# A change to a kernel

A Trainium2 kernel in Tile. Each change is traced through the code before it is run; then its result is given, and at the end why.

## The inputs

The reference program's inputs, by name, type and shape:

~~~text
x: float32 [4, 1024, 256]
ctx_1024: float32 [4, 77, 256]
mask_BxSxS2_bk1: bool [4, 1024, 77]
L0_attn_Wq: float32 [256, 256]
L0_attn_bq: float32 [256]
L0_attn_Wk: float32 [256, 256]
L0_attn_bk: float32 [256]
L0_attn_Wv: float32 [256, 256]
L0_attn_bv: float32 [256]
L0_attn_Wo: float32 [256, 256]
L0_attn_bo: float32 [256]
L0_attn_W_cross: float32 [16, 16, 16]
L0_attn_shift_weights: float32 [16, 8]
L0_attn_gate: float32 [16]
L0_xattn_Wq: float32 [256, 256]
L0_xattn_Wk: float32 [256, 256]
L0_xattn_Wv: float32 [256, 256]
L0_xattn_Wo: float32 [256, 256]
L0_ffn_w_gate: int32 [768, 256]
L0_ffn_w_up: int32 [768, 256]
L0_ffn_w_down: int32 [256, 768]
~~~

## The kernel

This version passes the check below. Lines that stand in the diff are not repeated here, as marked.

~~~python
from contextlib import ExitStack
import concourse.bass as bass
import concourse.tile as tile
from concourse import mybir
from concourse.masks import make_identity
from concourse._compat import with_exitstack
F32 = mybir.dt.float32
F32R = mybir.dt.float32r
BF16 = mybir.dt.bfloat16
I32 = mybir.dt.int32
U8 = mybir.dt.uint8
AF = mybir.ActivationFunctionType
ALU = mybir.AluOpType
AX = mybir.AxisListType
PSUM = bass.MemoryType.PSUM
# ... lines 16 to 22 stand in the diff
    ctx: ExitStack,
    tc: tile.TileContext,
    x: bass.AP,
    enc: bass.AP,
    mask: bass.AP,
    Wq: bass.AP,
    bq: bass.AP,
    Wk: bass.AP,
    bk: bass.AP,
    Wv: bass.AP,
    bv: bass.AP,
    Wo: bass.AP,
    bo: bass.AP,
    W_cross: bass.AP,
    shift_weights: bass.AP,
    gate: bass.AP,
    xWq: bass.AP,
    xWk: bass.AP,
    xWv: bass.AP,
    xWo: bass.AP,
    w_gate: bass.AP,
    w_up: bass.AP,
    w_down: bass.AP,
    out: bass.AP,
):
    nc = tc.nc
    B, S, D = x.shape
    S2 = enc.shape[1]
    H = gate.shape[0]
    HD = D // H
    MS = shift_weights.shape[1]
    HID = w_gate.shape[0]
    NC = D // P
    NG = H // 4
    NHP = H // 2
    NT = S // P
    CH = 512
    NQ = S // CH
    QT = CH // P
    NH = HID // P
    HPC = P // HD
    NA = HPC // 2
    SCALE = HD ** (-0.5)
# ... lines 66 to 71 stand in the diff
    def pair():
        return pp.tile([P, 2, CH], F32, tag="pair", name="pair")
    def single():
# ... lines 75 to 105 stand in the diff
    nc.gpsimd.memset(blk, 1.0)
    for sgn, base in ((1, 0), (-1, HD - 1)):
        nc.gpsimd.affine_select(
            out=blk, in_=blk, compare_op=ALU.is_ge, fill=0.0, base=base,
            pattern=[[-HD * sgn, HPC]], channel_multiplier=sgn,
# ... lines 111 to 133 stand in the diff
    nc.scalar.dma_start(bv_b, bv.partition_broadcast(P))
    bqp = const.tile([P, NC], F32, name="bqp")
    bkp = const.tile([P, NC], F32, name="bkp")
    wqT = const.tile([P, NC, D], F32, name="wqT")
    wkT = const.tile([P, NC, D], F32, name="wkT")
    wvT = const.tile([P, NC, D], F32, name="wvT")
# ... lines 140 to 147 stand in the diff
    wdT = const.tile([P, NH, D], F32, name="wdT")
    xpool = ctx.enter_context(tc.tile_pool(name="xpool", bufs=2))
    def load_x(b):
        xt = xpool.tile([P, NT, D], F32, tag="x", name=f"x{b}")
        for n in range(NQ):
            nc.sync.dma_start(
                xt[:, n * QT : (n + 1) * QT, :],
                x[b, n * CH : (n + 1) * CH, :].rearrange("(t p) d -> p t d", p=P),
            )
        return xt
    x_next = load_x(0)
    stage_cm = tc.tile_pool(name="stage", bufs=1)
    stage = stage_cm.__enter__()
    def rows_in(src, n, dt, tag, eng):
# ... lines 162 to 167 stand in the diff
    wo_n = rows_in(Wo, NC, F32, "wo_n", nc.scalar)
    gt = stage.tile([P, NC], F32, name="gt")
    sw = stage.tile([P, NC, MS], F32, name="sw")
    wc = stage.tile([P, NC, HD], F32, name="wc")
    bqn = stage.tile([P, NC], F32, name="bqn")
    bkn = stage.tile([P, NC], F32, name="bkn")
    nc.scalar.dma_start(wc, W_cross.rearrange("(c h) f g -> (h f) c g", c=NC))
    with nc.allow_non_contiguous_dma(reason="small vectors, once"):
        nc.scalar.dma_start(bqn, bq.rearrange("(c p) -> p c", p=P))
        nc.sync.dma_start(bkn, bk.rearrange("(c p) -> p c", p=P))
        for c in range(NC):
            hs = slice(c * HPC, (c + 1) * HPC)
            nc.scalar.dma_start(
                gt[:, c : c + 1],
                gate[hs].unsqueeze(1).unsqueeze(2).to_broadcast([HPC, HD, 1]),
            )
            nc.sync.dma_start(
                sw[:, c, :],
                shift_weights[hs].unsqueeze(1).to_broadcast([HPC, HD, MS]),
            )
    gs = stage.tile([P, NC], F32, name="gs")
    nc.scalar.activation(gs, gt, AF.Sigmoid)
    g1 = stage.tile([P, NC], F32, name="g1")
    nc.vector.tensor_scalar(g1, gs, -1.0, 1.0, ALU.mult, ALU.add)
    bd = stage.tile([P, NC, P], F32, name="bd")
    for c in range(NC):
        mm = stage.tile([P, HPC, HD], F32, tag="mm", name="mm", bufs=2)
        for h in range(HPC):
            tz = stage.tile([P, HD, MS], F32, tag="tz", name="tz", bufs=2)
            nc.vector.tensor_copy(tz, sw[:, c, :].unsqueeze(1).to_broadcast([P, HD, MS]))
            nc.gpsimd.affine_select(
                out=tz, in_=tz, compare_op=ALU.is_equal, fill=0.0, base=-HD * h,
                pattern=[[-1, HD], [1, MS]], channel_multiplier=1,
            )
            nc.vector.tensor_reduce(mm[:, h, :], tz, AX.X, ALU.add)
        nc.vector.tensor_scalar(mm, mm, g1[:, c : c + 1], None, ALU.mult)
        wg_ = stage.tile([P, HD], F32, tag="wg_", name="wg_", bufs=2)
        nc.vector.tensor_scalar(wg_, wc[:, c, :], gs[:, c : c + 1], None, ALU.mult)
        nc.vector.tensor_tensor(
            mm, mm, wg_.unsqueeze(1).to_broadcast([P, HPC, HD]), ALU.add
        )
        nc.vector.tensor_scalar(mm, mm, SCALE, None, ALU.mult)
        nc.vector.tensor_tensor(
            mm, mm, blk.unsqueeze(2).to_broadcast([P, HPC, HD]), ALU.mult
        )
        nc.vector.tensor_copy(
            bd[:, c, :].rearrange("p (j f a) -> p j f a", j=2, f=HD),
            mm.rearrange("p (a j) f -> p j f a", j=2),
        )
    for ec in range(NC):
        t = single()
        for c in range(NC):
            nc.tensor.matmul(
                t[:, c * P : (c + 1) * P],
                wq_n[:, c, ec * P : (ec + 1) * P],
                bd[:, c, :],
                start=True, stop=True,
            )
        nc.vector.tensor_copy(wqT[:, ec, :], t[:, :D])
    t = single()
    for c in range(NC):
        nc.tensor.matmul(
            t[:, c : c + 1], bd[:, c, :], bqn[:, c : c + 1], start=True, stop=True
        )
    nc.vector.tensor_copy(bqp, t[:, :NC])
    t = single()
    nc.tensor.matmul(t[:, :NC], perm, bkn, start=True, stop=True)
    nc.vector.tensor_copy(bkp, t[:, :NC])
    def transposed(src, n, put):
        for fc in range(src.shape[2] // P):
            t = pair().rearrange("p a b -> p (a b)")
            for i in range(n):
                nc.tensor.transpose(
                    t[:, i * P : (i + 1) * P], src[:, i, fc * P : (fc + 1) * P], ident
                )
            put(fc, t[:, : n * P])
    def put_k(fc, t):
        for c in range(NC):
            nc.vector.tensor_copy(
                wkT[:, fc, c * P : (c + 1) * P].rearrange("p (j f a) -> p j f a", j=2, f=HD),
                t[:, c * P : (c + 1) * P].rearrange("p (a j f) -> p j f a", j=2, f=HD),
            )
    transposed(wk_n, NC, put_k)
    transposed(wv_n, NC, lambda fc, t: nc.vector.tensor_copy(wvT[:, fc, :], t))
    transposed(wo_n, NC, lambda fc, t: nc.vector.tensor_copy(woT[:, fc, :], t))
    stage_cm.__exit__(None, None, None)
    qk = ctx.enter_context(tc.tile_pool(name="qk", bufs=2))
    w4 = ctx.enter_context(tc.tile_pool(name="w4", bufs=4))
    wes = ctx.enter_context(tc.tile_pool(name="wes", bufs=6))
    wk2 = ctx.enter_context(tc.tile_pool(name="wk2", bufs=2))
    wk3 = ctx.enter_context(tc.tile_pool(name="wk3", bufs=2))
# ... lines 259 to 271 stand in the diff
        nc.sync.dma_start(en, enc.rearrange("b s d -> s b d"))
        enT = wes.tile([P, 2, CH], F32, tag="es", name="enT")[:, :, :SB]
        for c in range(NC):
            t = single()
            for b in range(B):
                nc.tensor.transpose(
                    t[:, b * S2 : (b + 1) * S2],
                    en[:, b, c * P : (c + 1) * P],
# ... lines 280 to 293 stand in the diff
            for c in range(NC):
                nc.tensor.matmul(
                    t[:S2, :D], enT[:, c, b * S2 : (b + 1) * S2], raw[1][:, c, :],
                    start=(c == 0), stop=(c == NC - 1),
                )
            nc.vector.tensor_copy(
                v2[:, b, : H * V1].rearrange("p (h w) -> p h w", w=V1)[:, :, 0:HD],
                t[:S2, :D].rearrange("p (h w) -> p h w", w=HD),
            )
        for w, wT in ((w_gate, wgT), (w_up, wuT), (w_down, wdT)):
            n_all, f = w.shape[0] // P, w.shape[1]
            step = max(1, 1024 // f)
            for n0 in range(0, n_all, step):
                n = min(step, n_all - n0)
                rows = w[n0 * P : (n0 + n) * P, :].rearrange("(n p) f -> p n f", p=P)
                wi = wide([P, n, f], "wi", I32)
                nc.sync.dma_start(wi, rows)
                wf = wide([P, n, f], "wf")
                nc.vector.tensor_scalar(wf, wi, 1.0 / 127.0, None, ALU.mult)
                transposed(
                    wf, n,
                    lambda fc, t, wT=wT, n0=n0, n=n: nc.vector.tensor_copy(
# ... lines 316 to 322 stand in the diff
            nc.vector.bn_stats(st[:, i, :], xt[:, n * QT + i, :])
            nc.vector.bn_aggr(mv[:, i, :], st[:, i, :])
        ve = small.tile([P, QT], F32, tag="ve", name="ve")
# ... lines 326 to 345 stand in the diff
        def rest(nat, g):
            t = single()
            for i in range(QT):
                nc.tensor.transpose(
                    t[:, i * P : (i + 1) * P], aS[:, i * P : (i + 1) * P], ident
                )
            tv = t.rearrange("p (i j w) -> p i j w", j=4, w=W)
            rd = small.tile([P, QT, 4], F32, tag="rd", name="rd")
            nc.vector.reciprocal(rd, tv[:, :, :, HD])
            nc.vector.tensor_tensor(
                nat[:, :, g * 4 * HD : (g + 1) * 4 * HD].rearrange(
                    "p i (j w) -> p i j w", w=HD
                ),
                tv[:, :, :, 0:HD],
                rd.unsqueeze(3).to_broadcast([P, QT, 4, HD]),
                ALU.mult,
# ... lines 362 to 375 stand in the diff
            for c in range(NC):
                nc.tensor.matmul(
                    t[:, i, :], aT[:, c, i * P : (i + 1) * P], w[:, c, :],
                    start=(c == 0), stop=(c == NC - 1),
# ... lines 380 to 403 stand in the diff
        for w, bias, order, name in (
# ... lines 405 to 417 stand in the diff
        for i in range(QT):
            for c in range(NC):
                nc.tensor.matmul(
                    t[:, i, :], xnT[:, c, i * P : (i + 1) * P], wvT[:, c, :],
                    start=(c == 0), stop=(c == NC - 1),
                )
        for i in range(QT):
            nc.vector.tensor_tensor(
                vs[:, i, : H * V1].rearrange("p (h w) -> p h w", w=V1)[:, :, 0:HD],
                t[:, i, :].rearrange("p (h w) -> p h w", w=HD),
                bv_b.rearrange("p (h w) -> p h w", w=HD),
                ALU.add,
            )
        xs = xt[:, n * QT : (n + 1) * QT, :]
        nc.gpsimd.tensor_tensor(
            xs, xs, bo_b.unsqueeze(1).to_broadcast([P, QT, D]), ALU.add
        )
        return (*got, vs)
    def self_attention(xt):
        qkv = [project(xt, n) for n in range(NQ)]
        steps = [(n, g) for n in range(NQ) for g in range(NG)]
        shifts = {}
        def maxima(n, g):
            q = qkv[n][0]
            nk = n + 1
            mt = small.tile([P, QT, 2, 2, nk], F32, tag="mt", name="mt")
            for i in range(QT):
                for kc in range(nk):
                    k = qkv[kc][1]
                    w = CH if kc < n else (i + 1) * P
                    for p in range(2):
                        hp = 2 * g + p
                        t = pair()
                        for j in range(2):
                            r = slice(64 * j, 64 * j + 64)
                            nc.tensor.matmul(
                                t[:, j, :w], q[r, hp, i * P : (i + 1) * P], k[r, hp, :w],
# ... lines 455 to 467 stand in the diff
            dst = mpad.rearrange("q i (j r) -> q (i j) r", j=2)[:, :, 0:4].rearrange(
                "q m (p d) -> q m p d", d=2
            )
            sh = [P, QT * 2, 2, 2]
            if nk == 1:
                nc.vector.tensor_copy(dst, mv[:, :, :, 0].unsqueeze(3).to_broadcast(sh))
            else:
                nc.vector.tensor_tensor(
                    dst, mv[:, :, :, 0].unsqueeze(3).to_broadcast(sh),
                    mv[:, :, :, 1].unsqueeze(3).to_broadcast(sh), ALU.max,
                )
            yield
            t = single()
            for i in range(QT):
# ... lines 482 to 488 stand in the diff
            shifts[n, g] = ms
            yield
        def all_maxima():
            for n, g in steps:
                yield from maxima(n, g)
        ahead = all_maxima()
        lag = []
        tails = []
        def pull(count):
            for _ in range(count):
                next(ahead, None)
        def weigh_older(keep):
            while len(lag) > keep:
                lag.pop(0)()
        def advance():
            for tail in list(tails):
                if next(tail, tails) is tails:
                    tails.remove(tail)
        def tail(acc, n, g, nat):
            rest = normalise(acc[0])
            yield
            rest(nat, g)
            if g == NG - 1:
                yield
                yield from out_proj(nat, woT, xt, n)
        def attend(n, g, nat):
            q = qkv[n][0]
            ms = shifts.pop((n, g))
            acc = []
            nk = (n + 1) * QT
            for kb in range(nk):
                kc, ki = divmod(kb, QT)
                k, vs = qkv[kc][1], qkv[kc][2]
                lo = max(kb - n * QT, 0) * P
                both = []
                for p in range(2):
                    hp = 2 * g + p
                    t = pair()
                    for j in range(2):
                        r = slice(64 * j, 64 * j + 64)
                        nc.tensor.matmul(
                            t[:, j, lo:], k[r, hp, ki * P : (ki + 1) * P], q[r, hp, lo:],
                            start=True, stop=False,
                        )
                    for j in range(2):
                        r = slice(64 * j, 64 * j + 64)
                        nc.tensor.matmul(
# ... lines 536 to 548 stand in the diff
                pull(1)
                def weigh(kb=kb, ki=ki, lo=lo, both=both, vs=vs):
                    if not acc:
                        acc.append(single())
                    for jj in range(4):
                        h = 4 * g + jj
                        nc.tensor.matmul(
                            acc[0][W * jj : W * (jj + 1), lo:],
                            vs[:, ki, V1 * h : V1 * h + W], both[jj // 2][:, jj % 2, lo:],
                            start=(kb == 0), stop=(kb == nk - 1),
                        )
                lag.append(weigh)
                weigh_older(1)
                advance()
                pull(1)
            pull(2)
            tails.append(tail(acc, n, g, nat))
        pull(2 * 4 + 2)
        nat = None
        for n, g in steps:
            if g == 0:
                nat = wide([P, QT, D], "nat")
            while (n, g) not in shifts:
                pull(1)
            attend(n, g, nat)
# ... lines 574 to 582 stand in the diff
                nc.tensor.matmul(
# ... lines 584 to 639 stand in the diff
        for hc in range(NH):
            if hc % 2 == 0:
                hT.append(wes.tile([P, 2, CH], F32, tag="es", name="hT"))
            t = pair()
            for k, w in enumerate((wgT, wuT)):
                for c in range(NC):
                    nc.tensor.matmul(
                        t[:, k, :], w[:, c, hc * P : (hc + 1) * P], xnT[:, c, :],
                        start=(c == 0), stop=(c == NC - 1),
                    )
            h = hT[hc // 2][:, hc % 2, :]
            nc.scalar.activation(h, t[:, 0, :], AF.Silu)
            nc.vector.tensor_tensor(h, h, t[:, 1, :], ALU.mult)
        t = pair().rearrange("p a (i d) -> p (a i) d", d=D)
        for i in range(QT):
            for hc in range(NH):
                nc.tensor.matmul(
                    t[:, i, :], hT[hc // 2][:, hc % 2, i * P : (i + 1) * P], wdT[:, hc, :],
                    start=(hc == 0), stop=(hc == NH - 1),
                )
        xs = xt[:, n * QT : (n + 1) * QT, :]
        nc.vector.tensor_tensor(xs, t, xs, ALU.add)
        nc.sync.dma_start(
            out[b, n * CH : (n + 1) * CH, :].rearrange("(t p) d -> p t d", p=P), xs
# ... lines 664 to 684 stand in the diff
    "x", "ctx_1024", "mask_BxSxS2_bk1",
    "L0_attn_Wq", "L0_attn_bq", "L0_attn_Wk", "L0_attn_bk", "L0_attn_Wv", "L0_attn_bv",
    "L0_attn_Wo", "L0_attn_bo", "L0_attn_W_cross", "L0_attn_shift_weights", "L0_attn_gate",
    "L0_xattn_Wq", "L0_xattn_Wk", "L0_xattn_Wv", "L0_xattn_Wo",
    "L0_ffn_w_gate", "L0_ffn_w_up", "L0_ffn_w_down",
]
_OUT = ((4, 1024, 256), "float32")
def kernel(**inputs):
    import numpy as _np
    import concourse.bacc as _bacc
    import concourse.tile as _tile
    from concourse import mybir as _mybir
    from concourse.bass_utils import run_bass_kernel_spmd as _run
    nc = _bacc.Bacc("TRN2", target_bir_lowering=False, num_devices=1)
    arrays, args = {}, []
    for name in _INS:
        a = _np.ascontiguousarray(inputs[name])
        arrays[f"in_{name}_dram"] = a
        args.append(nc.dram_tensor(f"in_{name}_dram", a.shape, _mybir.dt.from_np(a.dtype), kind="ExternalInput").ap())
    shape, dtype = _OUT
    args.append(nc.dram_tensor("out_dram", shape, _mybir.dt.from_np(_np.dtype(dtype)), kind="ExternalOutput").ap())
    with _tile.TileContext(nc) as tc:
        tile_decoder_layer(tc, *args)
    r = _run(nc, [arrays], core_ids=[0])
    return r.results[0]["out_dram"]
~~~

## The check

Each version is built for the chip and then run in the instruction-level simulator with its race detector on. The run must end, and the outputs must be finite and agree with the reference within bounds. A version can fail by a data race, a semaphore race, a deadlock, NaN or inf, wrong values, a read of memory that it has not written, or a refusal by the build. The simulator fills memory that was never written with NaN and refuses most reads of bytes that still belong to an earlier tile. Tile gives a tile its slot at its first write; tiles of one tag take their slots in the order in which the code first writes them, while other ready work may be reordered; a deadlock over slots is found when the kernel is built.

## Change 1, to the kernel above

~~~diff
--- before.py
+++ after.py
@@ -16,7 +16,7 @@
 ENG = mybir.EngineType
 P = 128
 CAUSAL = -1.0e30
-NEG = -1000000000.0
+OFF = 2.0**100
 EPS = 1e-05
 @with_exitstack
 def tile_decoder_layer(
@@ -66,6 +66,9 @@
     W = 32
     V1 = HD + 1
     SB = B * S2
+    S2P = S2 + S2 % 2
+    MA = 48
+    MB = S2 - MA
     const = ctx.enter_context(tc.tile_pool(name="const", bufs=1))
     pp = ctx.enter_context(tc.tile_pool(name="pp", bufs=3, space=PSUM))
     ps = ctx.enter_context(tc.tile_pool(name="ps", bufs=2, space=PSUM))
@@ -75,31 +78,23 @@
         return ps.tile([P, CH], F32, tag="single", name="single")
     ident = const.tile([P, P], F32, name="ident")
     make_identity(nc, ident)
-    perm = const.tile([P, P], F32, name="perm")
-    nc.vector.tensor_copy(
-        perm.rearrange("p (j f a) -> p j f a", j=2, f=HD),
-        ident.rearrange("p (a j f) -> p j f a", j=2, f=HD),
-    )
-    id2 = const.tile([P, 2, P], BF16, name="id2")
-    cm_qk = const.tile([P, 2, P], BF16, name="cm_qk")
-    cm_kq = const.tile([P, 2, P], BF16, name="cm_kq")
-    for half in range(2):
-        for r in range(2):
-            rows = slice(64 * r, 64 * r + 64)
-            nc.gpsimd.memset(id2[rows, half], 1.0)
-            nc.gpsimd.affine_select(
-                out=id2[rows, half], in_=id2[rows, half], compare_op=ALU.is_equal,
-                fill=0.0, base=64 * half, pattern=[[-1, P]], channel_multiplier=1,
-            )
-            for m, sgn in ((cm_qk, 1), (cm_kq, -1)):
-                nc.gpsimd.memset(m[rows, half], 0.0)
-                nc.gpsimd.affine_select(
-                    out=m[rows, half], in_=m[rows, half], compare_op=ALU.is_ge,
-                    fill=CAUSAL, base=64 * half * sgn, pattern=[[-sgn, P]],
-                    channel_multiplier=sgn,
-                )
-    neg_c = const.tile([P, 1], F32, name="neg_c")
-    nc.vector.memset(neg_c, NEG)
+    idb = const.tile([P, P], BF16, name="idb")
+    nc.vector.tensor_copy(idb, ident)
+    cm_qk = const.tile([P, P], BF16, name="cm_qk")
+    cm_kq = const.tile([P, P], BF16, name="cm_kq")
+    for m, sgn in ((cm_qk, 1), (cm_kq, -1)):
+        nc.gpsimd.memset(m, 0.0)
+        nc.gpsimd.affine_select(
+            out=m, in_=m, compare_op=ALU.is_ge, fill=CAUSAL, base=0, pattern=[[-sgn, P]],
+            channel_multiplier=sgn,
+        )
+    def add_rows(t, m):
+        for turn in range(2):
+            for j in range(2):
+                r = slice(64 * (j ^ turn), 64 * (j ^ turn) + 64)
+                nc.tensor.matmul(
+                    t(j), idb[r, :], m(r), start=False, stop=True, skip_group_check=True
+                )
     mhalf = const.tile([P, NT], F32, name="mhalf")
     nc.vector.memset(mhalf, -0.5)
     blk = const.tile([P, HPC], F32, name="blk")
@@ -111,23 +106,12 @@
         )
     mpad = const.tile([P, QT, P], F32, name="mpad")
     nc.gpsimd.memset(mpad, 0.0)
+    xpad = const.tile([P, QT, P], F32, name="xpad")
     odd = const.tile([P, 1], F32, name="odd")
     nc.gpsimd.memset(odd, 0.0)
-    sel_f = const.tile([P, 2, P], F32, name="sel_f")
-    nc.gpsimd.memset(sel_f, 0.0)
-    for p in range(2):
-        for j in range(2):
-            for d, v in ((0, 1.0), (1, -1.0)):
-                nc.gpsimd.affine_select(
-                    out=sel_f[:, p], in_=sel_f[:, p], compare_op=ALU.not_equal, fill=v,
-                    base=-(64 * j + 2 * p + d), pattern=[[0, P]], channel_multiplier=1,
-                )
-            nc.gpsimd.affine_select(
-                out=odd, in_=odd, compare_op=ALU.not_equal, fill=1.0,
-                base=-(64 * j + 2 * p + 1), pattern=[[0, 1]], channel_multiplier=1,
-            )
-    sel = const.tile([P, 2, P], F32R, name="sel")
-    nc.vector.tensor_copy(sel, sel_f)
+    sel = const.tile([P, NHP, P], F32R, name="sel")
+    selB = const.tile([P, P], F32R, name="selB")
+    k2s = const.tile([P, NHP * S2P + P - S2P], F32R, name="k2s")
     bo_b = const.tile([P, D], F32, name="bo_b")
     nc.scalar.dma_start(bo_b, bo.partition_broadcast(P))
     bv_b = const.tile([P, D], F32, name="bv_b")
@@ -140,8 +124,6 @@
     woT = const.tile([P, NC, D], F32, name="woT")
     xwq = const.tile([P, NC, D], F32, name="xwq")
     xwo = const.tile([P, NC, D], F32, name="xwo")
-    k2T = const.tile([P, NC, SB], F32, name="k2T")
-    k2d = const.tile([P, NC, HPC, S2], F32, name="k2d")
     v2 = const.tile([S2, B, H * V1 + W - V1], F32, name="v2")
     wgT = const.tile([P, NC, HID], F32, name="wgT")
     wuT = const.tile([P, NC, HID], F32, name="wuT")
@@ -162,6 +144,38 @@
         t = stage.tile([P, n, src.shape[1]], dt, tag=tag, name=tag)
         eng.dma_start(t, src.rearrange("(n p) f -> p n f", p=P))
         return t
+    sel_f = stage.tile([P, NHP, P], F32, name="sel_f")
+    nc.gpsimd.memset(sel_f, 0.0)
+    selB_f = stage.tile([P, P], F32, name="selB_f")
+    nc.gpsimd.memset(selB_f, 0.0)
+    for j in range(2):
+        for k in range(NHP):
+            nc.gpsimd.affine_select(
+                out=sel_f[:, k, :MA], in_=sel_f[:, k, :MA], compare_op=ALU.not_equal,
+                fill=1.0, base=-(64 * j + 2 * NHP), pattern=[[-1, MA]], channel_multiplier=1,
+            )
+            for d, v in ((0, 1.0), (1, -1.0)):
+                nc.gpsimd.affine_select(
+                    out=sel_f[:, k], in_=sel_f[:, k], compare_op=ALU.not_equal, fill=v,
+                    base=-(64 * j + 2 * k + d), pattern=[[0, P]], channel_multiplier=1,
+                )
+            nc.gpsimd.affine_select(
+                out=odd, in_=odd, compare_op=ALU.not_equal, fill=1.0,
+                base=-(64 * j + 2 * k + 1), pattern=[[0, 1]], channel_multiplier=1,
+            )
+        nc.gpsimd.affine_select(
+            out=selB_f[:, MA:S2], in_=selB_f[:, MA:S2], compare_op=ALU.not_equal, fill=1.0,
+            base=-64 * j, pattern=[[-1, MB]], channel_multiplier=1,
+        )
+    nc.vector.tensor_copy(sel, sel_f)
+    nc.vector.tensor_copy(selB, selB_f)
+    nc.vector.tensor_copy(k2s, sel_f[:, 0, 0:1].to_broadcast(k2s.shape))
+    nc.vector.tensor_scalar(k2s, k2s.bitcast(F32), 0.0, None, ALU.mult)
+    perm = stage.tile([P, P], F32, name="perm")
+    nc.vector.tensor_copy(
+        perm.rearrange("p (j f a) -> p j f a", j=2, f=HD),
+        ident.rearrange("p (a j f) -> p j f a", j=2, f=HD),
+    )
     wq_n = rows_in(Wq, NC, F32, "wq_n", nc.sync)
     wk_n = rows_in(Wk, NC, F32, "wk_n", nc.scalar)
     wv_n = rows_in(Wv, NC, F32, "wv_n", nc.sync)
@@ -259,13 +273,28 @@
     small = ctx.enter_context(tc.tile_pool(name="small", bufs=4))
     def wide(shape, name, dt=F32):
         return w4.tile(shape, dt, tag="w4", name=name)
+    dram = ctx.enter_context(
+        tc.tile_pool(name="dram", bufs=1, space=bass.MemoryType.DRAM)
+    )
+    k2_dram = dram.tile([2, P, NC, SB], F32, name="k2_dram")
+    def reorder(dst, src):
+        for c in range(NC):
+            for k in range(NC):
+                nc.gpsimd.tensor_copy(
+                    dst[:, c, k * P : (k + 1) * P].rearrange("p (j f a) -> p j f a", j=2, f=HD),
+                    src[:, c, k * P : (k + 1) * P].rearrange("p (a j f) -> p j f a", j=2, f=HD),
+                )
     def late_weights():
         raw = []
         for k, w in enumerate((xWk, xWv)):
             r = wide([P, NC, D], "raw")
             nc.sync.dma_start(r, w.rearrange("(n p) f -> p n f", p=P))
             raw.append(r)
-        nc.sync.dma_start(xwq, xWq.rearrange("(n p) f -> p n f", p=P))
+        r = wide([P, NC, D], "raw")
+        nc.sync.dma_start(r, xWq.rearrange("(n p) f -> p n f", p=P))
+        reorder(xwq, r)
+        xwk = wide([P, NC, D], "xwk")
+        reorder(xwk, raw[0])
         nc.sync.dma_start(xwo, xWo.rearrange("(n p) f -> p n f", p=P))
         en = wes.tile([P, 2, CH], F32, tag="es", name="en").rearrange("p a b -> p (a b)")
         en = en.rearrange("p (b d) -> p b d", d=D)[:S2, :B, :]
@@ -280,14 +309,21 @@
                     ident[:S2, :S2],
                 )
             nc.vector.tensor_copy(enT[:, c, :], t[:, :SB])
+        hi = wes.tile([P, 2, CH], F32R, tag="es", name="khi")[:, :, :SB]
+        lo = wes.tile([P, 2, CH], F32R, tag="es", name="klo")[:, :, :SB]
         for k in range(NC):
             t = single()
             for c in range(NC):
                 nc.tensor.matmul(
-                    t[:, :SB], raw[0][:, c, k * P : (k + 1) * P], enT[:, c, :],
-                    start=(c == 0), stop=(c == NC - 1),
-                )
-            nc.vector.tensor_copy(k2T[:, k, :], t[:, :SB])
+                    t[:, :SB],
+                    xwk[:, c, k * P : (k + 1) * P], enT[:, c, :], start=(c == 0), stop=(c == NC - 1),
+                )
+            nc.scalar.copy(hi[:, k, :], t[:, :SB])
+            nc.vector.tensor_tensor(
+                lo[:, k, :], t[:, :SB], hi[:, k, :].bitcast(F32), ALU.subtract
+            )
+        nc.sync.dma_start(k2_dram[0], hi.bitcast(F32))
+        nc.sync.dma_start(k2_dram[1], lo.bitcast(F32))
         nc.gpsimd.memset(v2, 1.0)
         for b in range(B):
             t = single()
@@ -316,7 +352,7 @@
                         wT[:, fc, n0 * P : (n0 + n) * P], t
                     ),
                 )
-    def layer_norm_T(xt, n):
+    def layer_norm(xt, n, keep=None):
         st = small.tile([P, QT, nc.vector.BN_STATS_DIM], F32, tag="st", name="st")
         mv = small.tile([P, QT, nc.vector.BN_AGGR_DIM], F32, tag="mv", name="mv")
         for i in range(QT):
@@ -326,20 +362,27 @@
         nc.vector.tensor_scalar(ve, mv[:, :, 1], EPS, None, ALU.add)
         rs = small.tile([P, QT], F32, tag="rs", name="rs")
         nc.gpsimd.tensor_tensor(rs, ve, mhalf[:, :QT], ALU.pow)
+        if keep is not None:
+            nc.gpsimd.tensor_tensor(rs, rs, keep, ALU.mult)
+        xn = wide([P, QT, D], "xn")
+        for i in range(QT):
+            nc.vector.tensor_scalar(
+                xn[:, i, :], xt[:, n * QT + i, :], mv[:, i, 0:1], rs[:, i : i + 1],
+                ALU.subtract, ALU.mult,
+            )
+        return xn
+    def transpose_rows(xn):
         t = pair()
         for i in range(QT):
-            xn = wk3.tile([P, D], F32, tag="xn", name="xn")
-            nc.vector.tensor_scalar(
-                xn, xt[:, n * QT + i, :], mv[:, i, 0:1], rs[:, i : i + 1],
-                ALU.subtract, ALU.mult,
-            )
             for c in range(NC):
                 nc.tensor.transpose(
-                    t[:, c, i * P : (i + 1) * P], xn[:, c * P : (c + 1) * P], ident
+                    t[:, c, i * P : (i + 1) * P], xn[:, i, c * P : (c + 1) * P], ident
                 )
         xnT = wide([P, NC, CH], "xnT")
         nc.scalar.copy(xnT, t)
         return xnT
+    def layer_norm_T(xt, n):
+        return transpose_rows(layer_norm(xt, n))
     def normalise(acc):
         aS = wk2.tile([P, CH], F32, tag="aS", name="aS")
         nc.scalar.copy(aS, acc)
@@ -362,14 +405,7 @@
             )
         return rest
     def out_proj(nat, w, xt, n):
-        t = pair()
-        for i in range(QT):
-            for c in range(NC):
-                nc.tensor.transpose(
-                    t[:, c, i * P : (i + 1) * P], nat[:, i, c * P : (c + 1) * P], ident
-                )
-        aT = wide([P, NC, CH], "aT")
-        nc.scalar.copy(aT, t)
+        aT = transpose_rows(nat)
         yield
         t = pair().rearrange("p a (i d) -> p (a i) d", d=D)
         for i in range(QT):
@@ -380,24 +416,21 @@
                 )
         xs = xt[:, n * QT : (n + 1) * QT, :]
         nc.vector.tensor_tensor(xs, t, xs, ALU.add)
-    def spread(t, bias, order, name):
-        y = wide([P, NC, CH], "y")
-        for c in range(NC):
-            nc.scalar.activation(y[:, c, :], t[:, c, :], AF.Identity, bias=bias[:, c : c + 1])
-        hi = wk2.tile([P, NC, CH], F32R, tag="hi", name="hi", bufs=1)
-        nc.vector.tensor_copy(hi, y)
-        lo = wk2.tile([P, NC, CH], F32R, tag="lo", name="lo", bufs=1)
-        nc.gpsimd.tensor_tensor(lo, y, hi.bitcast(F32), ALU.subtract)
-        o = qk.tile([P, NHP, CH], F32R, tag=name, name=name)
+    def spread(t, c, o, order, scale=1.0, bias=0.0):
+        hi = wk2.tile([P, CH], F32R, tag="hi", name="hi")
+        nc.scalar.activation(hi, t, AF.Identity, bias=bias, scale=scale)
+        lo = wk2.tile([P, CH], F32R, tag="lo", name="lo")
+        if scale == 1.0:
+            nc.vector.scalar_tensor_tensor(lo, t, bias, hi.bitcast(F32), ALU.add, ALU.subtract)
+        else:
+            nc.vector.scalar_tensor_tensor(lo, t, scale, hi.bitcast(F32), ALU.mult, ALU.subtract)
         for r, part in ((0, hi), (1, lo)):
-            for c in range(NC):
-                for k in [k for k in range(4) if order[k] == r]:
-                    for j in range(2):
-                        nc.sync.dma_start(
-                            o[64 * j + HD * k : 64 * j + HD * (k + 1), NA * c : NA * (c + 1), :].bitcast(F32),
-                            part[64 * j : 64 * (j + 1), c, :].bitcast(F32),
-                        )
-        return o
+            for k in [k for k in range(4) if order[k] == r]:
+                for j in range(2):
+                    nc.sync.dma_start(
+                        o[64 * j + HD * k : 64 * j + HD * (k + 1), NA * c : NA * (c + 1), :].bitcast(F32),
+                        part[64 * j : 64 * (j + 1), :].bitcast(F32),
+                    )
     def project(xt, n):
         xnT = layer_norm_T(xt, n)
         got = []
@@ -405,13 +438,15 @@
             (wqT, bqp, (0, 0, 1, 1), "q"), (wkT, bkp, (0, 1, 0, 1), "k"),
         ):
             t = pair()
+            o = qk.tile([P, NHP, CH], F32R, tag=name, name=name)
             for k in range(NC):
                 for c in range(NC):
                     nc.tensor.matmul(
                         t[:, k, :], w[:, c, k * P : (k + 1) * P], xnT[:, c, :],
                         start=(c == 0), stop=(c == NC - 1),
                     )
-            got.append(spread(t, bias, order, name))
+                spread(t[:, k, :], k, o, order, bias=bias[:, k : k + 1])
+            got.append(o)
         vs = qk.tile([P, QT, H * V1 + W - V1], F32, tag="v", name="vs")
         nc.gpsimd.memset(vs, 1.0)
         t = pair().rearrange("p a (i d) -> p (a i) d", d=D)
@@ -455,13 +490,7 @@
                                 start=True, stop=True,
                             )
                         if kc == n:
-                            for half in range(2):
-                                for j in range(2):
-                                    r = slice(64 * j, 64 * j + 64)
-                                    nc.tensor.matmul(
-                                        t[:, j, w - P : w], id2[r, half], cm_qk[r, half],
-                                        start=False, stop=True, skip_group_check=True,
-                                    )
+                            add_rows(lambda j: t[:, j, w - P : w], lambda r: cm_qk[r, :])
                         nc.vector.tensor_reduce(mt[:, i, :, p, kc], t[:, :, :w], AX.X, ALU.max)
                         yield
             mv = mt.rearrange("q i j p k -> q (i j) p k")
@@ -482,7 +511,7 @@
                 nc.tensor.transpose(t[:, i * P : (i + 1) * P], mpad[:, i, :], ident)
             mh = wk2.tile([P, CH], F32R, tag="mh", name="mh", bufs=1)
             nc.scalar.copy(mh, t)
-            ms = wk2.tile([P, CH], F32R, tag="ms", name="ms")
+            ms = wk2.tile([P, CH], F32R, tag="ms", name="ms", bufs=4)
             nc.vector.scalar_tensor_tensor(
                 ms, t, odd, mh.bitcast(F32), ALU.mult, ALU.subtract
             )
@@ -536,13 +565,7 @@
                             t[:, j, lo:], sel[r, p, :], ms[r, lo:], start=False, stop=True
                         )
                     if kb >= n * QT:
-                        for half in range(2):
-                            for j in range(2):
-                                r = slice(64 * j, 64 * j + 64)
-                                nc.tensor.matmul(
-                                    t[:, j, lo : lo + P], id2[r, half], cm_kq[r, half],
-                                    start=False, stop=True, skip_group_check=True,
-                                )
+                        add_rows(lambda j: t[:, j, lo : lo + P], lambda r: cm_kq[r, :])
                     es = wes.tile([P, 2, CH], F32, tag="es", name="es")
                     nc.scalar.activation(es[:, :, lo:], t[:, :, lo:], AF.Exp)
                     both.append(es)
@@ -574,9 +597,54 @@
         weigh_older(0)
         while tails:
             advance()
-    def cross_attention(b, xt, mk, n):
-        xnT = layer_norm_T(xt, n)
-        q2 = wide([P, NC, CH], "q2")
+    def mix(streams):
+        live = [[s, 0.0, 0.0] for s in streams]
+        now = 0.0
+        while live:
+            s = min(live, key=lambda s: (max(s[2], now), s[1]))
+            now = max(now, s[2])
+            step = next(s[0], None)
+            if step is None:
+                live.remove(s)
+                continue
+            now += step[0]
+            s[1] += step[0]
+            s[2] = now + step[1]
+    def mask_tiles(b):
+        mk = xpool.tile([P, NT, S2], U8, tag="mk", name="mk", bufs=1)
+        nc.sync.dma_start(mk, mask[b].rearrange("(t p) s -> p t s", p=P))
+        keep = xpool.tile([P, NT], F32, tag="keep", name="keep", bufs=1)
+        nc.vector.tensor_reduce(keep, mk, AX.X, ALU.min)
+        nc.vector.tensor_scalar(keep, keep, -1.0, 1.0, ALU.mult, ALU.add)
+        mneg = xpool.tile([P, NT, S2P], BF16, tag="mneg", name="mneg", bufs=1)
+        nc.gpsimd.memset(mneg, 0.0)
+        nc.vector.tensor_scalar(mneg[:, :, :S2], mk, -OFF, None, ALU.mult)
+        return mk, keep, mneg
+    def load_keys(b):
+        for c in range(NC):
+            for k, r in enumerate((0, 1, 0, 1)):
+                for j in range(2):
+                    nc.sync.dma_start(
+                        k2s[64 * j + HD * k : 64 * j + HD * (k + 1), : NHP * S2P].rearrange(
+                            "f (h s) -> f h s", s=S2P
+                        )[:, NA * c : NA * (c + 1), :S2].bitcast(F32),
+                        k2_dram[r, 64 * j : 64 * (j + 1), c, b * S2 : (b + 1) * S2].rearrange(
+                            "(f a) s -> f a s", a=NA
+                        ),
+                    )
+    def cross_attention(b, xt, masks, n):
+        mk, keep, mneg = masks
+        it = slice(n * QT, (n + 1) * QT)
+        xn = layer_norm(xt, n, keep[:, it])
+        yield 0.0, 2.0
+        xnT = transpose_rows(xn)
+        nc.gpsimd.memset(xpad, 0.0)
+        for j in range(2):
+            nc.vector.tensor_scalar(
+                xpad[:, :, 64 * j : 64 * j + MB], mk[:, it, MA:], -OFF, None, ALU.mult
+            )
+        yield 1.0, 2.0
+        q = qk.tile([P, NHP, CH], F32R, tag="q", name="q2")
         t = pair()
         for k in range(NC):
             for c in range(NC):
@@ -584,56 +652,98 @@
                     t[:, k, :], xwq[:, c, k * P : (k + 1) * P], xnT[:, c, :],
                     start=(c == 0), stop=(c == NC - 1),
                 )
-        nc.scalar.activation(q2, t, AF.Copy, scale=SCALE)
+            spread(t[:, k, :], k, q, (0, 0, 1, 1), scale=SCALE)
+            yield 1.7, 0.0
+        def transposed_pad():
+            t = single()
+            for i in range(QT):
+                nc.tensor.transpose(t[:, i * P : (i + 1) * P], xpad[:, i, :], ident)
+            return t
+        t = transposed_pad()
+        mB = wk2.tile([P, CH], F32R, tag="ms", name="mB", bufs=4)
+        nc.scalar.copy(mB, t)
+        for j in range(2):
+            nc.vector.tensor_scalar(
+                xpad[:, :, 64 * j + 2 * NHP : 64 * j + 64], mk[:, it, :MA], OFF, None, ALU.mult
+            )
+        yield 0.5, 5.0
+        mt = small.tile([P, QT, 2, NHP], F32, tag="mx", name="mx", bufs=2)
+        for g in range(NG):
+            for i2 in range(0, QT, 2):
+                t = pair()
+                tv = t[:, :, : 4 * S2P].rearrange("q j (i p s) -> q j i p s", p=2, s=S2P)
+                for j in range(2):
+                    for p in range(2):
+                        r = slice(64 * j, 64 * j + 64)
+                        for i in range(2):
+                            hp = 2 * g + p
+                            nc.tensor.matmul(
+                                tv[:, j, i, p, :],
+                                q[r, hp, (i2 + i) * P : (i2 + i + 1) * P],
+                                k2s[r, hp * S2P : (hp + 1) * S2P],
+                                start=(p == 0 and i == 0), stop=False, skip_group_check=True,
+                            )
+                add_rows(
+                    lambda j: tv[:, j],
+                    lambda r: mneg[r, n * QT + i2 : n * QT + i2 + 2, :].unsqueeze(2).to_broadcast(
+                        [64, 2, 2, S2P]
+                    ),
+                )
+                for i in range(2):
+                    nc.vector.tensor_reduce(
+                        mt[:, i2 + i, :, 2 * g : 2 * g + 2], tv[:, :, i, :, :S2], AX.X, ALU.max
+                    )
+                yield 0.6, 0.0
+        for j in range(2):
+            nc.vector.tensor_copy(
+                xpad[:, :, 64 * j : 64 * j + 2 * NHP].rearrange("q i (h d) -> q i h d", d=2),
+                mt[:, :, j, :].unsqueeze(3).to_broadcast([P, QT, NHP, 2]),
+            )
+        yield 0.0, 2.0
+        t = transposed_pad()
+        mh = wk2.tile([P, CH], F32R, tag="mh", name="mh", bufs=1)
+        nc.scalar.copy(mh, t)
+        ms = wk2.tile([P, CH], F32R, tag="ms", name="ms", bufs=4)
+        nc.vector.scalar_tensor_tensor(ms, t, odd, mh.bitcast(F32), ALU.mult, ALU.subtract)
+        yield 0.5, 2.5
         nat = wide([P, QT, D], "nat")
-        for gp in range(NG // 2):
-            pT = [
-                wes.tile([P, 2, CH], F32, tag="es", name="pT")[:S2] for _ in range(4)
-            ]
-            for i in range(QT):
-                t = pair()
-                for k in range(2):
+        back = None
+        for g in range(NG + 2):
+            both = []
+            if g < NG:
+                for p in range(2):
+                    hp = 2 * g + p
+                    t = pair()
+                    for lhs, rhs, first, last in (
+                        (k2s[:, hp * S2P : hp * S2P + P], q[:, hp, :], True, False),
+                        (sel[:, hp, :], ms, False, False),
+                        (selB, mB, False, True),
+                    ):
+                        for j in range(2):
+                            r = slice(64 * j, 64 * j + 64)
+                            nc.tensor.matmul(t[:, j, :], lhs[r], rhs[r], start=first, stop=last)
+                    es = wes.tile([P, 2, CH], F32, tag="es", name="es")
+                    nc.scalar.activation(es[:S2], t[:S2], AF.Exp)
+                    both.append(es)
+                    yield 0.8, 0.0
+            if g > 1:
+                rest(nat, g - 2)
+                yield 0.5, 0.0
+            if back:
+                acc = single()
+                for jj in range(4):
+                    h = 4 * (g - 1) + jj
                     nc.tensor.matmul(
-                        t[:, k, : 4 * S2], q2[:, gp, i * P : (i + 1) * P],
-                        k2d[:, gp, 4 * k : 4 * k + 4].rearrange("p j k -> p (j k)"),
+                        acc[W * jj : W * (jj + 1), :], v2[:, b, V1 * h : V1 * h + W],
+                        back[jj // 2][:S2, jj % 2, :],
                         start=True, stop=True,
                     )
-                sc = t[:, :, : 4 * S2].rearrange("p k (j s) -> p k j s", s=S2)
-                for k in range(2):
-                    nc.vector.copy_predicated(
-                        sc[:, k], mk[:, n * QT + i, :].unsqueeze(1).to_broadcast([P, 4, S2]),
-                        neg_c.unsqueeze(2).to_broadcast([P, 4, S2]),
-                    )
-                mx = small.tile([P, 2, 4], F32, tag="mx", name="mx")
-                nc.vector.tensor_reduce(mx, sc, AX.X, ALU.max)
-                pr = wk2.tile([P, 2, 4, S2], F32, tag="pr", name="pr")
-                nc.vector.tensor_tensor(
-                    pr, sc, mx.unsqueeze(3).to_broadcast([P, 2, 4, S2]), ALU.subtract
-                )
-                nc.scalar.activation(pr, pr, AF.Exp)
-                t = pair().rearrange("p a (j q) -> p a j q", q=P)
-                for k in range(2):
-                    for j in range(4):
-                        nc.tensor.transpose(t[:S2, k, j, :], pr[:, k, j, :], ident)
-                for k in range(2):
-                    for jp in range(2):
-                        nc.scalar.copy(
-                            pT[2 * k + jp][:, :, i * P : (i + 1) * P],
-                            t[:S2, k, 2 * jp : 2 * jp + 2, :],
-                        )
-            for k in range(2):
-                g = 2 * gp + k
-                acc = single()
-                for j in range(4):
-                    h = 4 * g + j
-                    nc.tensor.matmul(
-                        acc[W * j : W * (j + 1), :], v2[:, b, V1 * h : V1 * h + W],
-                        pT[2 * k + j // 2][:, j % 2, :],
-                        start=True, stop=True,
-                    )
-                normalise(acc)(nat, g)
+                rest = normalise(acc)
+                yield 1.0, 0.0
+            back = both
+        yield 0.0, 1.5
         for _ in out_proj(nat, xwo, xt, n):
-            pass
+            yield 1.0, 2.0
     def ffn(b, xt, n):
         xnT = layer_norm_T(xt, n)
         hT = []
@@ -664,21 +774,16 @@
         )
     for b in range(B):
         xt = x_next
-        mk = xpool.tile([P, NT, S2], U8, tag="mk", name=f"mk{b}")
-        nc.sync.dma_start(mk, mask[b].rearrange("(t p) s -> p t s", p=P))
+        masks = mask_tiles(b)
         if b + 1 < B:
             x_next = load_x(b + 1)
         with tc.manual_schedule(engines={ENG.PE}):
             self_attention(xt)
         if b == 0:
             late_weights()
-        for c in range(NC):
-            nc.gpsimd.tensor_tensor(
-                k2d[:, c], k2T[:, c, b * S2 : (b + 1) * S2].unsqueeze(1).to_broadcast([P, HPC, S2]),
-                blk.unsqueeze(2).to_broadcast([P, HPC, S2]), ALU.mult,
-            )
-        for n in range(NQ):
-            cross_attention(b, xt, mk, n)
+        load_keys(b)
+        with tc.manual_schedule(engines={ENG.PE}):
+            mix([cross_attention(b, xt, masks, n) for n in range(NQ)])
         for n in range(NQ):
             ffn(b, xt, n)
 _INS = [
~~~

### Trace

1. The diff, hunk by hunk.
 - `OFF = 2.0**100` replaces `NEG`; `S2P`, `MA = 48` and `MB` are new.
 - `id2` becomes `idb`, `cm_qk`/`cm_kq` shrink, and `add_rows` crosses row halves.
 - `xpad` is new, a single const tile. `sel` grows; `selB` and `k2s` are new; `perm` and the fp32 sources move to `stage`.
 - `k2_dram` and `reorder` are new. `late_weights` writes key hi/lo parts from tag `es`.
 - `layer_norm` is split, with a `keep` factor; `out_proj` shares `transpose_rows`; `spread` works per c.
 - `ms` gets `bufs=4`.
 - `mix`, `mask_tiles` and `load_keys` are new. `cross_attention` becomes a generator, and two of them are interleaved under a manual PE order.

2. Dimensions. `order` has 4 entries of HD rows in 64, so HD=16, H=16, NC=2, NG=4, NHP=8, HPC=8, NA=4, QT=4, NQ=2. `MA` = 64 - 2*NHP = 48. `sel_f[:, k, :MA]` gets 1 where p = 64j+16+s, so rows 16..63 of a half carry mask columns 0..47. Rows 2k and 2k+1 carry +1 and -1. `selB_f` has 1 at row 64j+s, column 48+s, for s < MB. Self-attention still uses `sel[r, p, :]`; rows 4..63 of `ms` are zero there because `mpad` is zero, so the wider `sel` adds nothing. Closed by `nc.gpsimd.memset(mpad, 0.0)`.

3. `add_rows`. Turn 0 multiplies rows 64j of `idb` into bank j, turn 1 the other half, and the two sum to a full identity product. Do two row tiles meet in one bank? The order is (rows 0, bank 0), (rows 64, bank 1), (rows 64, bank 0), (rows 0, bank 1). The Trainium skill's PSUM page warns that different row tiles must not access one bank at once. The third product streams behind the second on the same rows, and the first began before the second with equal length, so the overlap is not evident. A small risk on this point remains.

4. `k2s`. Width is NHP*S2P + P - S2P, and the last slice starts at 7*S2P and is 128 wide, ending exactly there. It is initialised from `sel_f` and multiplied by 0 before any DMA, so pad columns are written. `reorder` puts head 8k+2a+j at j*64+f*4+a. `load_keys` splits 64 rows as (f a) into [16, 4, S2], which agrees with `NA * c : NA * (c + 1)`. `k2_dram` is filled for both r before `load_keys(0)`. Closed.

5. Maxima bank use: per j only `(p == 0 and i == 0)` has start. The other three pieces find cleared bits and overwrite, and `add_rows` then accumulates. 4*S2P must be at most 512, and the old `4 * S2` slice had the same bank limit. The `tensor_reduce` shapes are [P,2,2,S2] to [P,2,2]. Closed.

6. Slots under interleaving.
 - Tag `es`, 6 slots: each stream can hold 4 (`back` plus `both`), 8 in total. Does the 7th block for ever? Its score pair stays held, at most 2 of 3 pairs, while the other stream's `acc` matmuls need only `back` tiles already written. Those release 2, so it clears.
 - `w4`: xn, xnT of both streams make 4; each `nat` follows a released xn.
 - `ms`: two `mB` and two `ms`, 4 slots.
 - `aS`: one per stream, and `rest(nat, g - 2)` precedes the next `normalise`.
 - `q`: 2 for two streams. No cycle found.

7. `xpad` is one const tile used by both generators. Who writes and who reads it, in the order `mix` traces? Call n=0 stream A and n=1 stream B.
 - A: layer norm, yields (0, 2), ready 2. B: the same, ready 2.
 - now=2, A: `nc.gpsimd.memset(xpad, 0.0)`, then columns 64j..64j+MB from A's `mk[:, it, MA:]` times -OFF; yields (1, 2), now=3, ready 5.
 - Keys are then A (5, 1) and B (3, 0), so B runs: memset of the same `xpad`, then B's mask; now=4, ready 6.
 - now=5, A projects k=0, now=6.7. B (6.7, 1) projects k=0, now=8.4. The tie goes to A for k=1, now=10.1; then B for k=1, now=11.8.
 - A resumes: `transposed_pad()` reads `xpad`.
 It holds B's mask, since B's memset and writes were traced after A's. Tile orders accesses as traced, so this is no race; A's `mB` simply carries B's mask for key columns 48 and up.

8. Next trip. After that read A writes `xpad[:, :, 64 * j + 2 * NHP : 64 * j + 64]` with `mk[:, it, :MA]` times +OFF, and yields (0.5, 5): now=12.3, ready 17.3. B is ready at 12.3 and runs its own `transposed_pad()`. Columns 0..15 of each half still hold B's -OFF mask, but columns 16..63 now hold A's +OFF mask. B's `mB` takes them all.
 Does `selB` read those rows? It selects rows 64j..64j+MB-1. For MB > 16 (S2 > 64), rows 16..MB-1 are selected. The parity term in `S2P = S2 + S2 % 2` suggests an odd length, and the two-part mask at 48 suggests one well above it.
 For such S2 the score of key 48+16 in B receives +2^100 wherever A's mask covers key 0. The `sel` product adds no mask to columns from 48 up, so nothing cancels it. `nc.scalar.activation(es[:S2], t[:S2], AF.Exp)` then takes exp of about 1.27e30, which is inf. It enters the numerator and the sum column of `v2`, and `reciprocal` gives 0, so inf * 0 is NaN.

9. Could the second use of `xpad` be right? After its own read, B writes its +OFF mask over columns 16..63. A's maxima go to columns 0..15 only, then `yield 0.0, 2.0` hands over again before the read. A's `ms` therefore holds B's mask for keys 0..47, and possibly B's maxima. With a query-dependent mask, masked keys of A are admitted and allowed ones dropped. An all-masked row of A has maximum -OFF, so +OFF is added, uncancelled where B's mask is clear: another inf. With S2 at most 64 the result would mostly be finite and wrong.

10. The precision scheme alone is consistent: `ms` = t*odd - mh gives -hi and lo, `sel` turns them into -(hi+lo), and `keep` zeroes q on fully masked rows. Without interleaving it would work. The shared `xpad` across yields is certain on every schedule, because the trace order fixes it. The row-tile question of step 3 ranks below it. The remaining choice is between inf and finite wrong values: with a query-dependent mask and S2 above 64, inf in `es` is met before any comparison. The forecast is inf or NaN, with wrong values as the alternative.

Verdict before the run: it produces NaN or inf (chance of passing: 5 in 100).

### Result

The version failed with a data race.

~~~text
PsumBankConflict: PSUM bank conflict (core 0): PE WRITE(pair_722) and the earlier PE WRITE(pair_722) both use PSUM bank 0, partitions 0-31, and nothing orders them: the earlier instruction is PE instruction #71 and engine PE is only synchronized with PE instructions through #57. PSUM collision: two Tensor Engine matmuls from different row tiles (stationary operands at SBUF partitions 0 and 64, tiling mode 64x128) write the same PSUM bank quadrant (partitions 0-127 and 0-127) without ordering. The PE array runs different row tiles of one tiling mode concurrently; on trn2 this is NRT error 1004 (PSUM_COLLISION) at 4 or more fp32 columns per matmul and silently wrong sums at 1-2 columns.
Prior Instruction I-725 :  PE Matmult out=[dt.float32@pair_722_set:[[1024, 128], [1, 128]]] in=[dt.bfloat16@cm_qk_71_set:[[128, 64], [1, 128]], dt.bfloat16@idb_69_set:[[128, 64], [1, 128]]] start_tensor_calc=False stop_tensor_calc=True tile_size=(64, 128) tile_position=(0, 0) ldweights=False 
Current Instruction I-727 :  PE Matmult out=[dt.float32@pair_722_set:[[1024, 128], [1, 128]]] in=[dt.bfloat16@cm_qk_71_set+8192:[[128, 64], [1, 128]], dt.bfloat16@idb_69_set+8192:[[128, 64], [1, 128]]] start_tensor_calc=False stop_tensor_calc=True tile_size=(64, 128) tile_position=(64, 0) ldweights=False 
~~~

## Trying a fix

Step 3 listed this crossing order but left it as a small risk. In `add_rows`, I-725 (turn 0, j=0) writes bank 0 of `pair_722` from the row tile at 0, and I-727 (turn 1, j=0) writes it from the row tile at 64. Both are 64x128, PE is synchronised only through #57, and I-725 is #71; queue order does not order row tiles. The expression `64 * (j ^ turn)` set it off. A repair must keep two 64-row tiles out of one bank. One 128-row product per bank does this for every caller without duplicating `mneg`. Steps 7 to 9 hold as a second fault: both generators share `xpad`. `mpad` is idle then, so it can serve the second stream and be zeroed again afterwards.

~~~diff
--- before.py
+++ after.py
@@ -90,10 +90,8 @@
         )
     def add_rows(t, m):
-        for turn in range(2):
-            for j in range(2):
-                r = slice(64 * (j ^ turn), 64 * (j ^ turn) + 64)
-                nc.tensor.matmul(
-                    t(j), idb[r, :], m(r), start=False, stop=True, skip_group_check=True
-                )
+        for j in range(2):
+            nc.tensor.matmul(
+                t(j), idb, m(slice(0, P)), start=False, stop=True, skip_group_check=True
+            )
     mhalf = const.tile([P, NT], F32, name="mhalf")
     nc.vector.memset(mhalf, -0.5)
@@ -633,5 +631,5 @@
                         ),
                     )
-    def cross_attention(b, xt, masks, n):
+    def cross_attention(b, xt, masks, n, xpad):
         mk, keep, mneg = masks
         it = slice(n * QT, (n + 1) * QT)
@@ -687,5 +685,5 @@
                     lambda j: tv[:, j],
                     lambda r: mneg[r, n * QT + i2 : n * QT + i2 + 2, :].unsqueeze(2).to_broadcast(
-                        [64, 2, 2, S2P]
+                        [P, 2, 2, S2P]
                     ),
                 )
@@ -784,5 +782,6 @@
         load_keys(b)
         with tc.manual_schedule(engines={ENG.PE}):
-            mix([cross_attention(b, xt, masks, n) for n in range(NQ)])
+            mix([cross_attention(b, xt, masks, n, (xpad, mpad)[n]) for n in range(NQ)])
+        nc.gpsimd.memset(mpad, 0.0)
         for n in range(NQ):
             ffn(b, xt, n)
~~~

The full identity times all 128 mask rows gives the sum that the two halves gave, and no bank sees two row tiles of one mode. Each stream now owns its pad, and `mpad` is zero again before the next self-attention, at no cost in space. The new risk is a 128-row product directly behind a 64-row one in the same bank; the message speaks only of tiles of one mode. Slots of tag `es` under interleaving remain a lesser doubt. Chance of passing: 77 in 100.

The patched version passed the check.

The run confirms that the check accepts one 128-row product per bank behind the 64-row ones, and the version passes; the patched version was not run on a chip. The patch cures the fault. The change's split into two 64-row products is given up. No run tested the pads alone; lending `mpad` makes the next zeroing wait for the second stream's reads, and a pool tile per generator would also mend that. The try's "must" is too strict: a wait between the two row tiles that write one bank would also have met the rule.

## Why change 1 failed

The rule comes from the PSUM page of the Trainium skill and from the message: different row tiles must not write one bank at the same time, and software must order them. Before the change `id2[r, half]` held each half of the identity on both row halves, so row tile `j` wrote only bank `j`.

A chip is exposed too: the page measured error 1004 at 4 or more fp32 columns, and here there are 128. This exact sequence on a chip was not run.

The trace in hindsight. Step 3 went wrong. It found the right order, rows 0 then rows 64 into bank 0, quoted the warning, and then set it aside with "so the overlap is not evident". That rested on assumed stream timing. Start order and equal length are no ordering, and no wait stands between the products in `add_rows`. The printed slice `j ^ turn` alone showed it.

Step 5 closed the cross-attention maxima without asking the same of its `add_rows` call. Step 10 then ranked the conflict below `xpad`, although `self_attention(xt)` is traced before `mix(...)`. Its sentence "Without interleaving it would work" is false as well: the reported pair lies in `maxima`, which the interleaving of `cross_attention` does not touch.

The `xpad` fault of steps 7 to 9 follows from the code; recounting `mix` gives the same times, up to 12.3. Step 9's "another inf" does not follow, though, and "Steps 7 to 9 hold" went too far there: by the same count B writes its maxima into `xpad` between A's write and A's read, so A's `ms` holds B's maxima and B's mask, not A's own maximum of -OFF. Its effect was not run. The patched version does not have it: one generator keeps `xpad` and the other takes `mpad`.

To carry over. When a change places products in different row tiles of one tiling mode, list for each PSUM bank and 32-partition quadrant the row tiles that write it; writes from two different row tiles there without a wait or an explicit drain between them are a conflict, whatever the issue order suggests.
